# A change to a kernel

A Trainium2 kernel in raw Bass. Each change is traced through the code before it is run; then its result is given, and at the end why.

## The inputs

From the reference program:

~~~python
kernel_name = 'mk_sandwich_d1_jaxref_r4_2019e7'
~~~

The reference program's inputs, by name, type and shape:

~~~text
L0_attn_x: float32 [4, 1024, 512]
L0_attn_w_qkv: float32 [1536, 512]
L0_attn_b_qkv: float32 [1536]
L0_attn_w_out: float32 [512, 512]
L0_attn_b_out: float32 [512]
L0_ffn_router_weight: float32 [8, 512]
L0_ffn_gate_up_proj: float32 [8, 704, 512]
L0_ffn_down_proj: float32 [8, 512, 352]
L0_ffn_sh_gate_w: float32 [1408, 512]
L0_ffn_sh_up_w: float32 [1408, 512]
L0_ffn_sh_down_w: float32 [512, 1408]
L0_ffn_shared_gate_w: float32 [1, 512]
~~~

## The kernel

This version passes the check below. Parts that the changes do not touch are left out, as marked.

~~~python
import itertools
import math
from contextlib import ExitStack
import numpy as np
import concourse.bass as bass
from concourse import mybir
ALU = mybir.AluOpType
ACT = mybir.ActivationFunctionType
F32 = mybir.dt.float32
F32R = mybir.dt.float32r
I32 = mybir.dt.int32
AX = mybir.AxisListType
P = 128
D = 512
KT = D // P
HEADS, HD = 16, 32
GH = P // HD
G = HEADS // GH
TOK = 512
NC = TOK // P
NB = 8
SEQ = 1024
NCH = NB * NC
E, I_MOE, I_SH = 8, 352, 1408
NT = I_SH // P
NF = NB * NT
R = E + 1
EPS = 1e-5
RSQRT_GUESS = float(0x5F3759DF)
UNIT = 768
WGU, WDN = 2, 3
RAW = 3
NW = 16
WAS = 4
WAR = 2 * KT
RWW = KT * R
RWPAD = P - 2 * R
GT = 256
NG = (2 * NB * TOK + E * (GT - 1)) // GT
SUB = GT // P
SHORT = (8, 17, 26, 35)
SUBS = [1 if g in SHORT else SUB for g in range(NG)]
GROUP = [g for g in range(NG) for s in range(SUBS[g])]
PART = [s for g in range(NG) for s in range(SUBS[g])]
FULLS = [sum(n == SUB for n in SUBS[:g]) for g in range(NG + 1)]
NJ = len(GROUP)
NZ = NG // 3
ZROWS = NG * GT // NZ
GU = 2 * I_MOE
DT = 3
DROWS = (P, P, I_MOE - 2 * P)
XG = 8
SPLITS_PER_STEP = 4
FW = 16
LEAD = 8
FINALS_FROM, FINALS_TO = 4, 4
LAST = (NB - 1) * NC
FINAL_GROUPS = [range(q, min(q + 2 * NC, LAST)) for q in range(0, LAST, 2 * NC)] + [range(q, q + 2) for q in range(LAST, NCH, 2)]
FINAL_OF = {q: i for i, group in enumerate(FINAL_GROUPS) for q in group}
DX = D + 2
NY = 4
BEFORE = 7
INTERLEAVED = 62
BETWEEN_BLOCKS = 16
PERIOD, FILL_FROM = 44, 60
F_MOE = BEFORE * NT
PLACES = {
    "xin": (-24, -23.77, -23.55, -23.52,),
    "N1A": (1.77,),
    "N1B": (3,),
    "N1": (3.48, 4, 5.45, 6.45,),
    "T1": (5.2, 6.53, 7.2, 8.2,),
    "wa": (7.18, 7.36, 7.54, 7.72, 10.45, 10.01, 12.45, 13.45, 14.45, 15.45, 16.45, 18.77, 23.15, 23.3, 23.45, 23.2,),
    "QK": (10, 11, 12, 13.15, 14, 15, 16, 16.71,),
    "xr": (24, 24.3, 44.45, 44.67,),
    "Z": (16.22, 18.45, 20.6, 21.3, 25.39, 26.39, 28.54, 28.94, 33.63, 33.94, 36.79, 37.49, 41.99, 43.47, 44.92, 45.69,),
    "KT": (18, 27.12, 35.35, 42.69,),
    "S": (19, 20, 22.82, 23.75, 27.39, 27.94, 30.85, 30.94, 35.49, 36.49, 38.49, 39.49, 43.69, 44.69, 46.69, 47.69,),
    "V": (21.15, 21.85, 23.3, 23.85,),
    "IP": (22.07, 24.69, 29.48, 32.03, 37.88, 40.58, 46.23, 48.78,),
    "ST": (25, 32.53, 41.49, 49.32,),
    "OUT": (29.18, 35.39, 43.94, 50.69,),
    "LO": (36.6, 51,),
    "LN": (37.92, 53.57,),
    "L": (38.45, 53.52,),
    "LX": (39.49, 54.8,),
    "x1o": (39.67, 41.23, 52.1, 54.3,),
    "T2": (41.6, 42.6, 56, 56.74,),
    "xto": (58.7,),
    "R1": (58,),
    "R2": (59.41,),
    "SM1": (59.42,),
    "SM2": (60.46,),
    "SM3": (61.11,),
    "SM4": (62.49,),
    "CM": (62.12,),
    "RK": (64.43,),
    "sc": (59.36,),
    "PG": (66.47,),
    "W": (),
    "ws": (),
}
OPENING = {
    "xin": (0, 0, 0, 0,),
    "wa": (0, 0.1, 0.2, 0.3, 0.4, 0.5, 0.6, 0.7, 11, 12, 13, 14, 17, 18, 19, 20,),
    "W": (3.07, 3.17, 7.17, 8.17, 10.88, 11.32, 13.32, 14.32, 15.32, 16.32, 17.32, 18.17, 23.02, 23.17, 23.32, 23.47,),
    "ws": (3.07, 3.17, 7.17, 8.17, 10.88, 11.32, 13.32, 14.32, 15.32, 16.32, 17.32, 18.17, 23.02, 23.17, 23.32, 23.47,),
    "N1A": (1.77,),
    "N1B": (3,),
    "N1": (2.61, 3.16, 4.61, 5.61,),
    "T1": (4.47, 5.8, 6.47, 6.59,),
    "QK": (10.32, 11.32, 12.32, 13.47, 14.32, 15.32, 16.32, 17.03,),
    "Z": (16.22, 18.45, 20.6, 21.3, 25.39, 26.39, 28.54, 28.94, 34.49, 34.8, 37.65, 38.35, 42.17, 43.65, 45.1, 45.87,),
    "KT": (18, 27.12, 37.13, 42.87,),
    "S": (19, 20, 22, 23.75, 27.39, 27.94, 30.85, 30.94, 36.35, 37.35, 39.35, 40.35, 43.87, 44.87, 46.87, 47.87,),
    "V": (21.15, 21.85, 23.3, 23.85,),
    "IP": (21.6, 24.6, 29.39, 31.94, 39.04, 41.35, 46.32, 48.87,),
    "ST": (25, 32.94, 42.35, 49.87,),
    "OUT": (28.27, 35.39, 44.8, 50.87,),
}
ARGS = {"Z": (NC, G), "S": (NC, G), "IP": (NC, 2)}
def attention_offsets(a):
    s = []
    for kind, places in PLACES.items():
        if a == 0:
            places = OPENING.get(kind, places)
        if a == 0 and kind == "xto":
            continue
        shape = ARGS.get(kind, (len(places),) if len(places) > 1 else ())
        for args, at in zip(itertools.product(*(range(n) for n in shape)), places):
            s.append((at, (kind, a, *args)))
    if a == 0:
        for i in range(NZ):
            s.append((20 + 8 * (i // G) + i % G, ("zf", a, i)))
    return s
def ffn_parts(n):
    first = [("GA", n)]
    second = [("UP", n), ("SI", n)]
    third = []
    f, t = divmod(n, NT)
    if n % F_MOE:
        first.insert(0, ("HH", n - 1))
        first.insert(1, ("HL", n - 1))
    if n + 1 < NF:
        first.insert(0, ("SPL", n + 1, 0))
        second.insert(0, ("SPL", n + 1, 1))
        for half in range(2):
            u = 2 * (n + 1) + half + RAW
            if u < 2 * NF:
                (first, second)[half].insert(1, ("raw", u))
    if n % F_MOE:
        third += ffn_down(n - 1)
    if t == 0 and n != F_MOE:
        if f:
            first.insert(0, ("xti", f))
    return [first, second, third]
def ffn_last(n):
    return [("HH", n), ("HL", n)] + ffn_down(n)
def ffn_down(n):
    f, t = divmod(n, NT)
    out = [("DN", n)]
    if t == NT - 1:
        for c in range(NC):
            out += [("EV", f, c), ("sho", f, c)]
    return out
def split_plan():
    queue = [(kind, g, n) for g in range(1, NG) for kind, count in (("WG", KT), ("WD", DT)) for n in range(count)]
# ... lines 168 to 182 left out
    def split():
        if splits:
            kind, g, n = splits.pop(0)
            out.append((kind, g, n))
            if kind == "WG" and n == KT - 1 and g + 2 < NG:
                out.append(("rgu", g + 2))
            if kind == "WD" and n == DT - 1 and g + 1 < NG:
                out.append(("rdn", g + 1))
# ... lines 191 to 209 left out
SPLIT_PLAN = split_plan()
def final_chunk(q):
    return [("FX", q), ("fo", q)]
PASSES = {"T1": 2, "QK": 12, "V": 12, "KT": 2, "S": 4, "IP": 6, "ST": 4, "OUT": 12, "T2": 2, "R1": 12, "R2": 2, "RK": 1,
          "GA": 12, "UP": 12, "DN": 12}
def passes(pieces):
    return sum(PASSES.get(p[0], 0) for p in pieces)
def schedule():
# ... lines 218 to 261 left out
    cut = ends.index(("EV", BEFORE - 1, 2))
    start, tail = moe_step(0), moe_step(NJ)
# ... lines 264 to 266 left out
    after = [part for n in range(F_MOE, NF) for part in ffn_parts(n)]
    seq += tail[:1] + after[0] + tail[1:]
    after[0] = []
    queue = []
# ... lines 271 to 279 left out
    for i, part in enumerate(after):
        seq += [p for p in part if p[0] not in ("EV", "sho")]
        upto = max(0, (i - FINALS_FROM + 1) * len(queue) // (len(after) - FINALS_FROM - FINALS_TO))
        for p in queue[given:upto]:
            seq += p
        given = max(given, upto)
    for p in ffn_last(NF - 1):
        if p[0] not in ("EV", "sho"):
            seq += [p]
    for i, group in enumerate(FINAL_GROUPS):
        if group[0] >= LAST:
            seq += [("FA", q) for q in group] + [("FR", i)]
    for q in range(LAST, NCH):
        seq += [("FX", q), ("FY", q), ("fz", q)]
    return seq
PIECES = schedule()
PARTS = {"N1A": "V", "N1B": "V", "N1": "A", "W": "AV", "T1": "PAV", "QK": "PA", "V": "PV", "KT": "PV", "Z": "A", "S": "PV",
         "IP": "PAV", "ST": "PV", "OUT": "PV", "LO": "V", "LN": "A", "L": "V", "LX": "A", "T2": "PAV", "R1": "PA", "R2": "PV",
         "SM1": "AV", "SM2": "V", "SM3": "V", "SM4": "V", "CM": "V", "RK": "PV", "PG": "V", "SP": "V",
         "SPL": "AV", "GA": "P", "UP": "P", "SI": "AV", "HH": "A", "HL": "V", "DN": "P", "EV": "A",
         "WG": "AV", "WD": "AV", "GU": "P", "HT": "PAV", "XT": "PAV", "MS": "AV", "MD": "PA",
         "FA": "V", "FR": "V", "FX": "A", "FY": "V",
         "zf": "G", "xin": "S", "xr": "S", "ws": "S", "x1o": "G", "xto": "G", "sc": "G", "sho": "G", "xg": "G", "rgu": "G", "rdn": "G",
         "wa": "S", "raw": "S", "xti": "S", "yo": "G", "fl": "S", "fx": "S", "fz": "S", "fo": "G"}
ORDER = {e: [p for p in PIECES if e in PARTS[p[0]]] for e in "PAVSG"}
PLACE = {e: {p: i + 1 for i, p in enumerate(ORDER[e])} for e in "PAV"}
BANKED = [p for p in ORDER["P"] if p[0] in
          ("T1", "QK", "V", "KT", "S", "IP", "ST", "OUT", "T2", "R1", "R2", "RK")]
ALONE = sum(p in BANKED for p in ORDER["P"][:ORDER["P"].index(("GA", 0))])
BANK = {p: i % 8 if i < ALONE else 6 + i % 2 for i, p in enumerate(BANKED)}
def bank_before(piece):
    i = BANKED.index(piece)
    return next((p for p in reversed(BANKED[:i]) if BANK[p] == BANK[piece]), None)
def last_alone(bank):
    return next(p for p in reversed(BANKED[:ALONE]) if BANK[p] == bank)
def done(engine, *piece):
    return PLACE[engine][piece]
R_THR = 0
R_LE = R_THR + 16
R_GIDX = R_LE + E * E
R_PCOL = R_GIDX + NG
R_CODE = R_PCOL + 1
R_TRI = R_CODE + NG
R_SUM = R_TRI + P
R_W = R_SUM + R
def build(nc, x, w_att, w_ffn, w_gu, w_dn, w_router, b_qk, b_v, b_out, t_mask, t_dq, t_dk, t_lam, t_blk, t_ident,
# ... lines 326 to 328 left out
    xt_d = nc.dram_tensor("xt_scratch", [NB, 2, P, KT * TOK], F32, kind="Internal").ap()
    acc_d = nc.dram_tensor("ffn_out", [NB * TOK + GT, D], F32, kind="Internal").ap()
    ws_d = nc.dram_tensor("att_w_split", [NW, 2, P, D], F32, kind="Internal").ap()
    xs_d = nc.dram_tensor("x1_normed_by_expert", [NG * GT, DX], F32, kind="Internal").ap()
    wgu_d = w_gu.rearrange("e p n -> (e p) n")
    wdn_d = w_dn.rearrange("e p n -> (e p) n")
    with ExitStack() as ctx:
        def sb(name, shape, dt=F32, scope=ctx):
            return scope.enter_context(nc.sbuf_tensor(name, [P] + shape, dt))
        def sem(name):
            return ctx.enter_context(nc.semaphore(name))
# ... lines 340 to 346 left out
        ids = sb("token_id", [NCH + SUB], I32)
# ... lines 348 to 360 left out
        def ffn_small(scope, tag):
            hid = sb("hidden" + tag, [TOK], scope=scope)
            return (hid, hid, sb("hidden_hi" + tag, [TOK], F32R, scope=scope),
                    sb("hidden_lo" + tag, [TOK], F32R, scope=scope))
        phase1 = ExitStack()
# ... lines 366 to 377 left out
        wa_lo = sb("att_w_lo", [WAS, D], F32R, scope=phase1)
        xin = sb("x_in", [NC, D], scope=phase1)
        nst = sb("x_stats", [NC, 6], scope=phase1)
        nmv = sb("x_mean_var", [NC, 2], scope=phase1)
        nvs = sb("x_var_scaled", [4, NC], scope=phase1)
        nrstd, nrtmp = sb("x_rstd", [NC], scope=phase1), sb("x_rstd_tmp", [NC], scope=phase1)
        nshift = sb("x_shift", [NC], scope=phase1)
        pst, pmv = sb("pair_stats", [2, 6], scope=phase1), sb("pair_mean_var", [2, 2], scope=phase1)
        pvs, prtmp = sb("pair_var_scaled", [4, 2], scope=phase1), sb("pair_rstd_tmp", [2], scope=phase1)
        orstd, oshift = sb("projected_rstd", [2], scope=phase1), sb("projected_shift", [2], scope=phase1)
        lrstd, lshift = sb("x1_rstd", [2], scope=phase1), sb("x1_shift", [2], scope=phase1)
        xn2 = sb("x1_normed", [NC, DX], scope=phase1)
        xa_hi = sb("x_normedT_hi", [KT, TOK], F32R, scope=phase1)
        xa_lo = sb("x_normedT_lo", [KT, TOK], F32R, scope=phase1)
        xs_hi = sb("xT_staged_hi", [KT, TOK], F32R, scope=phase1)
        xs_lo = sb("xT_staged_lo", [KT, TOK], F32R, scope=phase1)
        qT = sb("qT", [G, TOK], scope=phase1)
        kT = sb("kT", [G, TOK], scope=phase1)
        v = sb("v", [NC, D], scope=phase1)
        qz = sb("q_one_head", [2, GH, P], scope=phase1)
        qd = sb("q_decayed", [G, P], scope=phase1)
        kd = sb("k_decayed", [D], scope=phase1)
# ... lines 400 to 412 left out
        before = sb("chosen_before", [NC + 1, E], scope=phase1)
        posE = sb("pos_by_expert", [NC, E], scope=phase1)
        posT = sb("pos_masked", [2, NC, E], scope=phase1)
        cnt, pages, new, cum, page_end, page_base, away, fresh, had, had_end = (sb(n, [E], scope=phase1) for n in (
            "count", "pages", "pages_new", "pages_cum", "page_end", "page_base", "page_away", "page_fresh", "pages_had",
            "pages_had_end"))
        total = sb("pages_total", [1], scope=phase1)
        owner, owner_new, later = (sb(n, [NG], scope=phase1) for n in ("page_owner", "page_owner_new", "page_later"))
        above = sb("count_above", [E, 16], scope=phase1)
        upto_new = sb("pages_new_upto", [E, E], scope=phase1)
        past = sb("page_past", [NG, E], scope=phase1)
        rw_raw = xn2[:, 1, 0:RWW].rearrange("p (k r) -> p k r", r=R)
        unused_row = [xn2[:, 2 + i, :] for i in range(SUB)]
        raw_flat = raw[:, :, :].rearrange("p r u -> p (r u)")
        def wa_raw(u):
            i = u % WAR
            if i < KT:
                return raw_flat[:, i * D:(i + 1) * D]
            return (shs if i < KT + 2 else o)[:, i % 2, :]
        phase1.close()
        phase2 = ExitStack()
        sgm = sb("moe_silu", [2, I_MOE], scope=phase2)
# ... lines 435 to 437 left out
        y = sb("moe_y", [NY, D], scope=phase2)
        xg = sb("moe_x", [XG, DX], scope=phase2)
        mx_hi = sb("moe_xT_hi", [2, KT, P], F32R, scope=phase2)
        mx_lo = sb("moe_xT_lo", [2, KT, P], F32R, scope=phase2)
        rgu = sb("moe_gu_raw", [2, KT * GU], scope=phase2)
        rdn = sb("moe_dn_raw", [DT * D], scope=phase2)
        gu_hi = sb("moe_gu_hi", [2, KT, GU], F32R, scope=phase2)
        gu_lo = sb("moe_gu_lo", [2, KT, GU], F32R, scope=phase2)
# ... lines 446 to 454 left out
        fvs = sb("fin_var_scaled", [4, NCH], scope=phase3)
        frstd, frtmp = sb("fin_rstd", [NCH], scope=phase3), sb("fin_rstd_tmp", [NCH], scope=phase3)
        fshift = sb("fin_shift", [NCH], scope=phase3)
        phase3.close()
        ps = ctx.enter_context(nc.psum_tensor("banks", [P, 8, D], F32))
# ... lines 460 to 463 left out
        mxt, mht = ps[:, 6, :], ps[:, 7, 0:DT * P]
        const_in, late_in = sem("const_in"), sem("late_const_in")
        const_v, const_a, const_p = sem("const_v"), sem("const_a"), sem("const_p")
        p_piece, a_piece, v_piece = sem("pe_piece"), sem("act_piece"), sem("dve_piece")
        v_step = sem("dve_step")
        x_in = [sem(f"x_in{i}") for i in range(NC)]
        xr_in = [sem(f"x_residual_in{i}") for i in range(2)]
        wr_in = [sem(f"att_w_raw_in{i}") for i in range(WAR)]
        ws_out = [sem(f"att_w_split_out{i}") for i in range(WAS)]
        wa_in = [sem(f"att_w_in{i}") for i in range(WAS)]
        x1_out = [sem(f"x1_out{i}") for i in range(2)]
        xt_out = sem("xT_out")
        xt_in = [sem(f"xT_in{k}") for k in range(KT)]
        xt_used = sem("xT_used")
        xs_zero, acc_zero, unused_id = sem("x1_by_expert_zero"), sem("ffn_out_zero"), sem("unused_row_id")
        second_weight = sem("second_weight")
        xs_out = [sem(f"x1_by_expert_out{i}") for i in range(NC)]
        sh_out = [sem(f"shared_out{i}") for i in range(2)]
        raw_in = [sem(f"raw_in{i}") for i in range(RAW)]
        xg_in = [sem(f"moe_x_in{i}") for i in range(XG)]
        rgu_in = [sem(f"moe_gu_in{i}") for i in range(2)]
        rdn_in = sem("moe_dn_in")
        y_out = [sem(f"moe_y_added{i}") for i in range(SUB)]
        fin_in = [sem(f"fin_in{i}") for i in range(FW)]
        fx1_in = [sem(f"fin_x1_in{c}") for c in range(NC)]
        last_down, last_stored = sem("last_down"), sem("last_stored")
        out_stored = [sem(f"out_stored{i}") for i in range(FW)]
        N_CONST, N_LATE = 3, 11
        def small(n):
            return small1 if n < F_MOE else small3
        def added(j):
            return y_out[PART[j]], 16 * ((FULLS if PART[j] else range(NG))[GROUP[j]] + 1)
        def pool_piece(pool, kind, *args):
            if kind == "zf":
                a, i = args
                pool.wait_ge(p_piece, done("P", "S", a, *divmod(i, G)))
                if i == 0:
                    pool.wait_ge(const_p, SUB)
                    pool.wait_ge(unused_id, SUB)
                    tail = acc_d[(NB - 1) * TOK:, :].rearrange("(n p) d -> p n d", p=P)
                    pool.dma_start(out=tail, in_=unused_row[0][:, 0:D].unsqueeze(1).to_broadcast([P, NC + SUB, D])).then_inc(acc_zero, 16)
                rows = xs_d[i * ZROWS:(i + 1) * ZROWS, :].rearrange("(n s p) d -> s p n d", p=P, s=SUB)
                for k in range(SUB):
                    pool.dma_start(out=rows[k], in_=unused_row[k].unsqueeze(1).to_broadcast([P, ZROWS // GT, DX])
                                   ).then_inc(xs_zero, 16)
            elif kind == "x1o":
                a, c = args
                pool.wait_ge(v_piece, done("V", "L", a, c // 2))
                pool.dma_start(out=out_d[NC * a + c], in_=x1[:, c % 2, :]).then_inc(x1_out[c % 2], 16)
            elif kind == "xto":
                a, = args
                pool.wait_ge(v_piece, done("V", "T2", a, NC - 1))
                pool.dma_start(out=xt_d[a, 0], in_=xs_hi[:, :, :].rearrange("p k t -> p (k t)").bitcast(F32)).then_inc(xt_out, 16)
                pool.dma_start(out=xt_d[a, 1], in_=xs_lo[:, :, :].rearrange("p k t -> p (k t)").bitcast(F32)).then_inc(xt_out, 16)
            elif kind == "sc":
                a, = args
                pool.wait_ge(v_piece, max(done("V", "RK", a), done("V", "SM4", a)))
                if a == 0:
                    pool.wait_ge(xs_zero, 16 * SUB * NZ)
                for k in range(2):
                    for c in range(NC):
                        pool.indirect_dma_start(
                            out=xs_d[:, :], out_offset=bass.IndirectOffsetOnAxis(ap=posi[:, NC * a + c, k:k + 1], axis=0),
                            in_=xn2[:, c, :], in_offset=None).then_inc(xs_out[c], 16)
                    if k == 0:
                        for c in range(NC):
                            pool.wait_ge(xs_out[c], 32 * a + 16)
                        pool.tensor_copy(xn2[:, :, D], cw2[:, :]).then_inc(second_weight, 1)
                        pool.wait_ge(second_weight, a + 1)
            elif kind == "sho":
                f, c = args
                pool.wait_ge(a_piece, done("A", "EV", f, c))
                pool.dma_start(out=acc_d[(NC * f + c) * P:(NC * f + c + 1) * P, :], in_=shs[:, c % 2, :]).then_inc(sh_out[c % 2], 16)
            elif kind == "xg":
                j, = args
                if j >= XG:
                    pool.wait_ge(*added(j - XG))
                pool.indirect_dma_start(
                    out=xg[:, j % XG, :], out_offset=None, in_=xs_d[:, :],
                    in_offset=bass.IndirectOffsetOnAxis(ap=xidx[:, GROUP[j], PART[j]:PART[j] + 1], axis=0)).then_inc(xg_in[j % XG], 16)
            elif kind == "rgu":
                g, = args
                if g == 0:
                    pool.wait_ge(a_piece, done("A", "SM1", NB - 1))
                    pool.wait_ge(xt_out, 32 * (NB - 1))
                    for c in range(NC):
                        pool.wait_ge(xs_out[c], 32 * NB)
                    for i in range(2):
                        pool.wait_ge(x1_out[i], 16 * NCH // 2)
                    pool.wait_ge(v_piece, done("V", "SP", 5))
                if g >= 2:
# ... lines 555 to 565 left out
            elif kind == "yo":
# ... lines 567 to 572 left out
                if j == 0:
                    pool.wait_ge(acc_zero, 16)
                    for i in range(2):
                        pool.wait_ge(sh_out[i], 16 * BEFORE * NC // 2)
# ... lines 577 to 585 left out
        def last_use(a, u):
            if u < 0:
                a, u = a - 1, u + NW
            return ("QK", a, u) if u < 8 else ("V" if u < 12 else "OUT", a, NC - 1)
        def w_landed(a, u):
            return 32 * ((a - 1) * (NW // WAS) + u // WAS + 1)
        def sp_piece(sp, kind, *args):
            if kind == "xin":
                a, c = args
                if a:
                    sp.wait_ge(p_piece, done("P", "T1", a - 1, c))
                sp.dma_start(out=xin[:, c, :], in_=x_d[a, c]).then_inc(x_in[c], 16)
            elif kind == "xr":
                a, c = args
                n = a * (NC // 2) + c // 2
                if n:
                    sp.wait_ge(x1_out[c % 2], 16 * n)
                    sp.wait_ge(a_piece, done("A", "LX", *divmod(n - 1, 2)))
                sp.dma_start(out=x1[:, c % 2, :], in_=x_d[a, c]).then_inc(xr_in[c % 2], 16)
            elif kind == "wa":
# ... lines 606 to 629 left out
            elif kind == "xti":
                f, = args
                sp.wait_ge(xt_out, 32 * f)
                for k in range(KT):
# ... lines 634 to 637 left out
                    for i, dst in ((0, xt_hi), (1, xt_lo)):
                        sp.dma_start(out=dst[:, k, :].bitcast(F32),
                                     in_=xt_d[f, i][:, k * TOK:(k + 1) * TOK]).then_inc(xt_in[k], 16)
            elif kind == "fl":
                q, = args
# ... lines 643 to 649 left out
            elif kind == "fx":
                c, = args
                if c == 0:
                    for i in range(2):
                        sp.wait_ge(x1_out[i], 16 * NCH // 2)
                sp.dma_start(out=fx1[:, c, :], in_=out_d[LAST + c]).then_inc(fx1_in[c], 16)
            elif kind == "fz":
# ... lines 657 to 659 left out
        def fin_in_count(q):
            return 16 * (q // FW + 1)
        def three(pe, out_ap, l_hi, l_lo, r_hi, r_lo, start, stop):
            pe.matmul(out_ap, l_hi, r_hi, start=start, stop=False)
            pe.matmul(out_ap, l_hi, r_lo, start=False, stop=False)
            return pe.matmul(out_ap, l_lo, r_hi, start=False, stop=stop)
        def bank_of(piece):
            return ps[:, BANK[piece], :]
        def pe_evicted(pe, old):
            if "A" in PARTS[old[0]]:
                pe.wait_ge(a_piece, done("A", *old))
            if "V" in PARTS[old[0]]:
                pe.wait_ge(v_piece, done("V", *old))
        def pe_bank(pe, piece):
            old = bank_before(piece)
            if old:
                pe_evicted(pe, old)
            return bank_of(piece)
        def x1T(a):
            return (xs_hi, xs_lo) if a else (xt_hi, xt_lo)
        def pe_attention(pe, piece):
            kind, a, *args = piece
            b = pe_bank(pe, piece)
            if kind in ("T1", "T2"):
                c, = args
                pe.wait_ge(a_piece, done("A", "N1", a, c) if kind == "T1" else done("A", "LX", a, c // 2))
                normed = xn2[:, c, 0:D] if kind == "T2" else xin[:, c, :]
                for k in range(KT):
# ... lines 688 to 742 left out
            elif kind == "OUT":
                c, = args
                if c == 0:
# ... lines 746 to 748 left out
                    else:
                        pe.wait_ge(v_piece, done("V", "W", a, 15))
                pe.wait_ge(v_piece, done("V", "IP", a, c, 1))
                for k in range(KT):
                    mm = three(pe, b, oT_hi[:, k, :], oT_lo[:, k, :], wa_hi[:, k, :], wa_lo[:, k, :],
                               k == 0, k == KT - 1)
            elif kind == "R1":
                pe.wait_ge(v_piece, done("V", "T2", a, NC - 1))
                for k in range(KT):
                    both = rw[:, k * 2 * R:k * 2 * R + P]
                    pe.matmul(b, both, x1T(a)[0][:, k, :], start=k == 0, stop=False)
                    mm = pe.matmul(b, both, x1T(a)[1][:, k, :], start=False, stop=k == KT - 1)
            elif kind == "R2":
                pe.wait_ge(a_piece, done("A", "R1", a))
                for c in range(NC):
                    mm = pe.matmul(b[:, c * R:(c + 1) * R], lgT[0:2 * R, c * P:(c + 1) * P],
                                   route[0:2 * R, R_SUM:R_SUM + R],
                                   start=True, stop=True)
            elif kind == "RK":
                pe.wait_ge(v_piece, done("V", "CM", a))
                pe.matmul(b[:, 0:(NC + 1) * E], ones[:, :], before[:, :, :].rearrange("p c e -> p (c e)"),
                          start=True, stop=False)
# ... lines 771 to 773 left out
        def pe_ffn(pe, kind, n):
            f, t = divmod(n, NT)
            if kind in ("GA", "UP"):
# ... lines 777 to 788 left out
                for k in range(KT):
# ... lines 790 to 792 left out
                    elif kind == "GA" and t == 0 and k == 0:
                        pe.wait_ge(v_piece, done("V", "T2", 0, NC - 1))
                    mm = three(pe, dst, wgu_hi[:, n % WGU, ks], wgu_lo[:, n % WGU, ks],
                               xt_hi[:, k, :], xt_lo[:, k, :], k == 0, k == KT - 1)
# ... lines 797 to 858 left out
        def chunked(b):
            return b.rearrange("p (k t) -> p k t", t=P)
        def act_attention(act, piece):
            kind, a, *args = piece
            if "P" in PARTS[kind]:
                b = bank_of(piece)
                act.wait_ge(p_piece, done("P", *piece))
            if kind in ("T1", "T2"):
                c, = args
                if a > (kind == "T2") and c == 0:
                    act.wait_ge(p_piece, done("P", *(("V", a - 1, NC - 1) if kind == "T1" else ("R1", a - 1))))
                    if kind == "T2":
                        act.wait_ge(xt_out, 32 * (a - 1))
                op = act.copy((xa_hi if kind == "T1" else x1T(a)[0])[:, :, c * P:(c + 1) * P], chunked(b))
            elif kind == "N1":
                c, = args
                act.wait_ge(v_piece, done("V", "N1B", a))
                op = act.activation(xin[:, c, :], xin[:, c, :], ACT.Identity, bias=nshift[:, c:c + 1],
                                    scale=nrstd[:, c:c + 1])
            elif kind == "LN":
                h, = args
                act.wait_ge(v_piece, done("V", "LO", a, h))
                for i in range(2):
                    op = act.activation(o[:, i, :], o[:, i, :], ACT.Identity, bias=oshift[:, i:i + 1],
                                        scale=orstd[:, i:i + 1])
            elif kind == "LX":
                h, = args
                act.wait_ge(v_piece, done("V", "L", a, h))
                if (a, h) == (0, 1):
                    act.wait_ge(acc_zero, 16)
                    act.wait_ge(xs_zero, 16 * SUB * NZ)
                for i in range(2):
                    if a:
                        act.wait_ge(xs_out[2 * h + i], 32 * a)
                    op = act.activation(xn2[:, 2 * h + i, 0:D], x1[:, i, :], ACT.Identity, bias=lshift[:, i:i + 1],
                                        scale=lrstd[:, i:i + 1])
            elif kind == "W":
                u, = args
                act.wait_ge(wr_in[u % WAR], 16 * (u // WAR + 1))
                if u >= WAS:
# ... lines 899 to 917 left out
            elif kind == "IP":
                c, half = args
                if half == 0 and c > 0:
                    act.wait_ge(p_piece, done("P", "OUT", a, c - 1))
                elif half == 0 and a:
                    act.wait_ge(p_piece, done("P", "OUT", a - 1, NC - 1))
                op = act.copy(oT_hi[:, 2 * half:2 * half + 2, :], chunked(b[:, 0:2 * P]))
            elif kind == "R1":
                op = act.copy(lgT[0:2 * R, :], b[0:2 * R, :])
            elif kind == "SM1":
                act.wait_ge(v_piece, done("V", "SM1", a))
                act.activation(sm["z"][:, :, :], lg[:, :, E:R], ACT.Exp, scale=-1.0)
                op = act.activation(sm["e"][:, :, :], sm["d"][:, :, :], ACT.Exp)
# ... lines 931 to 957 left out
        def act_evict(act, f, c):
            q = NC * f + c
            act.wait_ge(p_piece, done("P", "DN", f * NT + NT - 1))
            if q >= 2:
                act.wait_ge(sh_out[c % 2], 16 * (q // 2))
            act.wait_ge(v_piece, done("V", "SM4", f))
            act.activation(shs[:, c % 2, :], acc[:, c, :], ACT.Copy, scale=sig[:, q:q + 1]).then_inc(a_piece, 1)
        def act_moe(act, kind, i, *args):
# ... lines 966 to 998 left out
        def act_final(act, q):
            act.wait_ge(v_piece, done("V", "FR", FINAL_OF[q]))
            act.activation(fsh[:, q, :], fsh[:, q, :], ACT.Identity, bias=fshift[:, q:q + 1],
                           scale=frstd[:, q:q + 1]).then_inc(a_piece, 1)
        steps = [0]
        def chain(ve, op):
            steps[0] += 1
            op.then_inc(v_step, 1)
            ve.wait_ge(v_step, steps[0])
# ... lines 1008 to 1021 left out
        def normalisers(ve, mean_var, n, vs, y_, t, shift):
            rsqrt(ve, mean_var[:, :, 1], n, vs, y_, t)
            return ve.scalar_tensor_tensor(out=shift, in0=mean_var[:, :, 0], scalar=-1.0, in1=y_, op0=ALU.mult,
                                           op1=ALU.mult)
        def pair_stats(ve, src):
            for i in range(2):
                op = ve.bn_stats(pst[:, i, :], src[:, i, :])
            chain(ve, op)
            for i in range(2):
                op = ve.bn_aggr(pmv[:, i, :], pst[:, i, :])
            chain(ve, op)
        def wide(t):
            return t.to_broadcast([P, NC, E])
        def first_of_largest(ve, src, largest, onehot):
            chain(ve, ve.tensor_reduce(sm[largest][:, :, :], sm[src][:, :, :], AX.X, ALU.max))
            chain(ve, ve.tensor_tensor(sm["oh"][:, :, :], sm[src][:, :, :], wide(sm[largest][:, :, :]), ALU.is_equal))
            chain(ve, ve.tensor_tensor(sm["key"][:, :, :], sm["oh"][:, :, :],
                                       rank[:, :].unsqueeze(1).to_broadcast([P, NC, E]), ALU.mult))
            chain(ve, ve.tensor_reduce(sm["km"][:, :, :], sm["key"][:, :, :], AX.X, ALU.max))
            return ve.tensor_tensor(onehot, sm["key"][:, :, :], wide(sm["km"][:, :, :]), ALU.is_equal)
        def dve_short_pages(ve, stage):
# ... lines 1043 to 1050 left out
            def over(t):
                return t.unsqueeze(1).to_broadcast([P, NG, NG])
            def down(t):
                return t.unsqueeze(2).to_broadcast([P, NG, NG])
            if stage == 0:
                ve.wait_ge(v_piece, done("V", "PG", NB - 1))
                ve.tensor_scalar(page, gidx, 1.0 / GT, None, ALU.mult)
                ve.tensor_scalar(last_page[:, :], had_end[:, :], -float(GT), None, ALU.add)
# ... lines 1059 to 1097 left out
        def dve_attention(ve, piece):
# ... lines 1099 to 1107 left out
            elif kind == "N1B":
                ve.wait_ge(v_piece, done("V", "N1A", a))
                for c in range(NC):
                    op = ve.bn_aggr(nmv[:, c, :], nst[:, c, :])
# ... lines 1112 to 1126 left out
            elif kind == "V":
                if a:
                    ve.wait_ge(p_piece, done("P", "ST", a - 1, args[0]))
                op = ve.tensor_tensor(v[:, args[0], :], b, bv[:, :], ALU.add)
            elif kind == "KT":
# ... lines 1132 to 1155 left out
            elif kind == "LO":
                h, = args
                ve.wait_ge(v_piece, done("V", "OUT", a, 2 * h + 1))
                pair_stats(ve, o)
                op = normalisers(ve, pmv, 2, pvs[:, :, :], orstd[:, :], prtmp[:, :], oshift[:, :])
            elif kind == "L":
                h, = args
                n = 2 * a + h
                ve.wait_ge(a_piece, done("A", "LN", a, h))
                for i in range(2):
                    ve.wait_ge(xr_in[i], 16 * (n + 1))
# ... lines 1167 to 1169 left out
                if n:
                    ve.wait_ge(a_piece, done("A", "LX", *divmod(n - 1, 2)))
                op = normalisers(ve, pmv, 2, pvs[:, :, :], lrstd[:, :], prtmp[:, :], lshift[:, :])
            elif kind == "R2":
                op = ve.tensor_copy(lg[:, :, :], b[:, 0:NC * R].rearrange("p (c r) -> p c r", r=R))
            elif kind == "SM1":
                ve.wait_ge(v_piece, done("V", "R2", a))
                l8 = lg[:, :, 0:E]
                chain(ve, ve.tensor_reduce(sm["max"][:, :, :], l8, AX.X, ALU.max))
                op = ve.tensor_tensor(sm["d"][:, :, :], l8, wide(sm["max"][:, :, :]), ALU.subtract)
            elif kind == "SM2":
                ve.wait_ge(a_piece, done("A", "SM1", a))
                chain(ve, ve.tensor_reduce(sm["sum"][:, :, :], sm["e"][:, :, :], AX.X, ALU.add))
                chain(ve, ve.reciprocal(sm["rcp"][:, :, :], sm["sum"][:, :, :]))
                chain(ve, ve.tensor_tensor(sm["p"][:, :, :], sm["e"][:, :, :], wide(sm["rcp"][:, :, :]), ALU.mult))
                op = first_of_largest(ve, "p", "m1", oh[0][:, :, :])
            elif kind == "SM3":
                ve.wait_ge(v_piece, done("V", "SM2", a))
                chain(ve, ve.scalar_tensor_tensor(out=sm["d"][:, :, :], in0=oh[0][:, :, :], scalar=-4.0,
                                                  in1=sm["p"][:, :, :], op0=ALU.mult, op1=ALU.add))
                op = first_of_largest(ve, "d", "m2", oh[1][:, :, :])
            elif kind == "SM4":
                ve.wait_ge(v_piece, done("V", "SM3", a))
                chain(ve, ve.tensor_tensor(sm["s"][:, :, :], sm["m1"][:, :, :], sm["m2"][:, :, :], ALU.add))
                chain(ve, ve.reciprocal(sm["rs"][:, :, :], sm["s"][:, :, :]))
# ... lines 1195 to 1199 left out
            elif kind == "CM":
                ve.wait_ge(v_piece, done("V", "SM3", a))
                ve.tensor_tensor(chosen[:, :, :], oh[0][:, :, :], oh[1][:, :, :], ALU.add)
                if a:
# ... lines 1204 to 1240 left out
            elif kind == "PG":
                gidx = route[:, R_GIDX:R_GIDX + NG]
                pcol = route[:, R_PCOL:R_PCOL + 1]
                ve.wait_ge(v_piece, done("V", "RK", a))
                ve.tensor_scalar(later[:, :], gidx, total[:, 0:1], None, ALU.is_ge)
                ve.tensor_tensor(past[:, :, :], gidx.unsqueeze(2).to_broadcast([P, NG, E]),
# ... lines 1247 to 1300 left out
        def dve_final(ve, kind, i):
# ... lines 1302 to 1312 left out
            elif kind == "FR":
# ... lines 1314 to 1318 left out
                chain(ve, op)
                rsqrt(ve, fmv[:, own, 1], len(group), fvs[:, :, own], frstd[:, own], frtmp[:, own])
                op = ve.scalar_tensor_tensor(out=fshift[:, own], in0=fmv[:, own, 0], scalar=-1.0, in1=frstd[:, own],
                                             op0=ALU.mult, op1=ALU.mult)
# ... lines 1323 to 1328 left out
        ATT = ("N1A", "N1B", "N1", "W", "T1", "QK", "V", "KT", "Z", "S", "IP", "ST", "OUT", "LO", "LN", "L", "LX", "T2", "R1", "R2",
               "SM1", "SM2", "SM3", "SM4", "CM", "RK", "PG")
        FFN = ("SPL", "GA", "UP", "SI", "HH", "HL", "DN")
        MOE = ("WG", "WD", "GU", "HT", "XT", "MS", "MD")
        @block.sync
        def _(sp):
            for p in ORDER["S"]:
                sp_piece(sp, *p)
            for i in range(FW):
                sp.wait_ge(out_stored[i], 16 * len(range(i, LAST, FW)))
            sp.wait_ge(last_stored, 16 * NC)
        @block.gpsimd
        def _(pool):
            for i in range(SUB):
                pool.memset(unused_row[i], 0.0).then_inc(const_p, 1)
            pool.wait_ge(wr_in[WAR - 1], 16)
            pool.dma_start(out=xn2[:, 1, 0:RWW + RWPAD], in_=w_router).then_inc(late_in, 16)
            pool.dma_start(out=bv[:, :], in_=b_v.partition_broadcast(P)).then_inc(late_in, 16)
            pool.dma_start(out=bo[:, :], in_=b_out.partition_broadcast(P)).then_inc(late_in, 16)
            for dst, src in ((mask, t_mask), (dq, t_dq), (dk, t_dk), (lam, t_lam), (blk, t_blk), (rank, t_rank),
                             (route, t_route), (ids, t_ids)):
                pool.dma_start(out=dst[tuple([slice(None)] * len(dst.shape))], in_=src).then_inc(late_in, 16)
            for p in ORDER["G"]:
                pool_piece(pool, *p)
        @block.tensor
        def _(pe):
            pe.wait_ge(const_in, 16 * N_CONST)
            for p in ORDER["P"]:
                if p == ("R1", 0):
                    pe.wait_ge(const_v, 8)
                    pe.wait_ge(const_a, 1)
                if p[0] in ATT:
                    pe_attention(pe, p)
                elif p[0] in FFN:
                    pe_ffn(pe, *p)
                else:
                    pe_moe(pe, *p)
        @block.scalar
        def _(act):
            for dst, src in ((newton, t_newton), (ident, t_ident), (bqk, b_qk)):
                act.dma_start(out=dst[:, :], in_=src).then_inc(const_in, 16)
            act.wait_ge(const_v, 7)
            act.activation(qT[:, 0, 0:1], ones[:, 0:1], ACT.Identity, bias=ones[:, 0:1], scale=ones[:, 0:1])
            for p in ORDER["A"]:
                if p == ("QK", 0, 0):
                    act.wait_ge(const_in, 16 * N_CONST)
                elif p == ("LN", 0, 0):
                    act.wait_ge(late_in, 16 * N_LATE)
                    act.copy(rw[:, KT * 2 * R:], xn2[:, 1, RWW:RWW + RWPAD])
                    act.copy(rw_halves[:, :, 0, :], rw_raw).then_inc(const_a, 1)
                if p[0] in ATT:
                    act_attention(act, p)
                elif p[0] in FFN:
                    act_ffn(act, *p)
                elif p[0] in MOE:
                    act_moe(act, *p)
                elif p[0] == "EV":
                    act_evict(act, *p[1:])
                else:
                    act_final(act, *p[1:])
        @block.vector
        def _(ve):
            ve.memset(qz[:, :, :, :], 0.0).then_inc(const_v, 1)
            ve.memset(state[:, :, :], 0.0).then_inc(const_v, 1)
            ve.memset(ones[:, :], 1.0).then_inc(const_v, 1)
            for t in (had, had_end, total, owner):
                ve.memset(t[:, :], 0.0).then_inc(const_v, 1)
            late = next(p for p in ORDER["V"] if p[0] in ("V", "KT"))
            for p in ORDER["V"]:
                if p == ("N1B", 0):
                    ve.wait_ge(const_in, 16 * N_CONST)
                elif p == late:
                    ve.wait_ge(late_in, 16 * N_LATE)
                    ve.wait_ge(const_p, SUB)
                    for i in range(SUB):
                        ve.tensor_copy(unused_row[i][:, D + 1:DX].bitcast(I32), ids[:, NCH + i:NCH + i + 1]).then_inc(unused_id, 1)
                elif p == ("L", 0, 0):
                    ve.wait_ge(const_a, 1)
                    ve.tensor_tensor(rw_halves[:, :, 1, :], rw_raw, rw_halves[:, :, 0, :].bitcast(F32), ALU.subtract).then_inc(const_v, 1)
                if p[0] == "SP":
                    dve_short_pages(ve, p[1])
                elif p[0] in ATT:
                    dve_attention(ve, p)
                elif p[0] in FFN:
                    dve_ffn(ve, *p)
                elif p[0] in MOE:
                    dve_moe(ve, *p)
                else:
                    dve_final(ve, *p)
def decay_tables():
# ... lines 1419 to 1429 left out
    return {
# ... lines 1431 to 1436 left out
        "rank": np.tile(np.arange(E, 0, -1, dtype=f), (P, 1)),
        "newton": np.tile(np.array([64, -64, -16, -4], f), (P, 1)),
# ... lines 1439 to 1453 left out
def kernel(L0_attn_x, L0_attn_w_qkv, L0_attn_b_qkv, L0_attn_w_out, L0_attn_b_out, L0_ffn_router_weight,
# ... lines 1455 to 1458 left out
    A = np.asarray
# ... lines 1460 to 1463 left out
    def stationary(w):
        return w.reshape(NT, P, KT, P).transpose(0, 3, 2, 1).reshape(NT, P, D)
# ... lines 1466 to 1486 left out
    args = {n: nc.dram_tensor(n, list(a.shape), mybir.dt.from_np(a.dtype), kind="ExternalInput").ap()
            for n, a in arrays.items()}
    out = nc.dram_tensor("out", [NB * TOK, D], F32, kind="ExternalOutput").ap()
# ... lines 1490 to 1493 left out
~~~

## The check

Each version is built for the chip and then run in the instruction-level simulator with its race detector on. The run must end, and the outputs must be finite and agree with the reference within bounds. A version can fail by a data race, a semaphore race, a deadlock, NaN or inf, wrong values, a read of memory that it has not written, or a refusal by the build. The simulator fills memory that was never written with NaN and refuses most reads of bytes that still belong to an earlier tile.

## Change 1, to the kernel above

~~~diff
--- before.py
+++ after.py
@@ -44,12 +44,13 @@
 PART = [s for g in range(NG) for s in range(SUBS[g])]
 FULLS = [sum(n == SUB for n in SUBS[:g]) for g in range(NG + 1)]
 NJ = len(GROUP)
-NZ = NG // 3
-ZROWS = NG * GT // NZ
+PAGES = [min(NG, ((a + 1) * 2 * TOK + E * (GT - 1)) // GT) for a in range(NB)]
+FILLS = [range(q, min(q + 3, PAGES[0])) for q in range(0, PAGES[0], 3)]
 GU = 2 * I_MOE
 DT = 3
 DROWS = (P, P, I_MOE - 2 * P)
 XG = 8
+FILL_AT = 32
 SPLITS_PER_STEP = 4
 FW = 16
 LEAD = 8
@@ -66,20 +67,20 @@
 F_MOE = BEFORE * NT
 PLACES = {
     "xin": (-24, -23.77, -23.55, -23.52,),
-    "N1A": (1.77,),
-    "N1B": (3,),
+    "N1A": (0.74,),
+    "N1B": (2.06,),
     "N1": (3.48, 4, 5.45, 6.45,),
     "T1": (5.2, 6.53, 7.2, 8.2,),
-    "wa": (7.18, 7.36, 7.54, 7.72, 10.45, 10.01, 12.45, 13.45, 14.45, 15.45, 16.45, 18.77, 23.15, 23.3, 23.45, 23.2,),
+    "wa": (7.18, 7.36, 7.54, 7.72, 10.45, 10.01, 12.45, 13.45, 14.45, 15.45, 16.45, 18.05, 23.15, 23.3, 21.66, 23.2,),
     "QK": (10, 11, 12, 13.15, 14, 15, 16, 16.71,),
     "xr": (24, 24.3, 44.45, 44.67,),
-    "Z": (16.22, 18.45, 20.6, 21.3, 25.39, 26.39, 28.54, 28.94, 33.63, 33.94, 36.79, 37.49, 41.99, 43.47, 44.92, 45.69,),
-    "KT": (18, 27.12, 35.35, 42.69,),
-    "S": (19, 20, 22.82, 23.75, 27.39, 27.94, 30.85, 30.94, 35.49, 36.49, 38.49, 39.49, 43.69, 44.69, 46.69, 47.69,),
+    "Z": (16.16, 18.39, 20.54, 21.24, 25.39, 26.39, 28.54, 28.94, 33.63, 33.94, 36.79, 37.49, 41.99, 43.47, 44.92, 45.69,),
+    "KT": (19.11, 27.12, 35.35, 42.69,),
+    "S": (18.94, 19.94, 22.76, 23.69, 27.39, 27.94, 30.85, 30.94, 35.49, 36.49, 38.49, 39.49, 43.69, 44.69, 46.69, 47.69,),
     "V": (21.15, 21.85, 23.3, 23.85,),
-    "IP": (22.07, 24.69, 29.48, 32.03, 37.88, 40.58, 46.23, 48.78,),
-    "ST": (25, 32.53, 41.49, 49.32,),
-    "OUT": (29.18, 35.39, 43.94, 50.69,),
+    "IP": (22.01, 24.63, 29.48, 32.03, 37.88, 40.58, 46.23, 48.78,),
+    "ST": (24.94, 32.53, 41.49, 49.32,),
+    "OUT": (29.12, 35.39, 43.94, 50.75,),
     "LO": (36.6, 51,),
     "LN": (37.92, 53.57,),
     "L": (38.45, 53.52,),
@@ -92,10 +93,10 @@
     "SM1": (59.42,),
     "SM2": (60.46,),
     "SM3": (61.11,),
-    "SM4": (62.49,),
+    "SM4": (61.37,),
     "CM": (62.12,),
-    "RK": (64.43,),
-    "sc": (59.36,),
+    "RK": (64.2,),
+    "sc": (59.69,),
     "PG": (66.47,),
     "W": (),
     "ws": (),
@@ -103,20 +104,37 @@
 OPENING = {
     "xin": (0, 0, 0, 0,),
     "wa": (0, 0.1, 0.2, 0.3, 0.4, 0.5, 0.6, 0.7, 11, 12, 13, 14, 17, 18, 19, 20,),
-    "W": (3.07, 3.17, 7.17, 8.17, 10.88, 11.32, 13.32, 14.32, 15.32, 16.32, 17.32, 18.17, 23.02, 23.17, 23.32, 23.47,),
-    "ws": (3.07, 3.17, 7.17, 8.17, 10.88, 11.32, 13.32, 14.32, 15.32, 16.32, 17.32, 18.17, 23.02, 23.17, 23.32, 23.47,),
+    "W": (3.07, 3.17, 7.17, 8.17, 10.88, 11.32, 13.32, 14.32, 15.32, 16.32, 17.32, 18.17, 23.9, 24.7, 25.4, 26.4,),
+    "ws": (3.07, 3.17, 7.17, 8.17, 10.88, 11.32, 13.32, 14.32, 15.32, 16.32, 17.32, 18.17, 24.2, 25, 25.7, 26.7,),
     "N1A": (1.77,),
     "N1B": (3,),
     "N1": (2.61, 3.16, 4.61, 5.61,),
     "T1": (4.47, 5.8, 6.47, 6.59,),
     "QK": (10.32, 11.32, 12.32, 13.47, 14.32, 15.32, 16.32, 17.03,),
-    "Z": (16.22, 18.45, 20.6, 21.3, 25.39, 26.39, 28.54, 28.94, 34.49, 34.8, 37.65, 38.35, 42.17, 43.65, 45.1, 45.87,),
-    "KT": (18, 27.12, 37.13, 42.87,),
-    "S": (19, 20, 22, 23.75, 27.39, 27.94, 30.85, 30.94, 36.35, 37.35, 39.35, 40.35, 43.87, 44.87, 46.87, 47.87,),
+    "Z": (16.22, 18.45, 20.6, 21.3, 25.39, 26.39, 28.54, 28.94, 34.74, 35.05, 37.9, 38.6, 42.17, 43.65, 45.1, 45.87,),
+    "KT": (18, 27.12, 37.38, 42.87,),
+    "S": (19, 20, 22, 23.75, 27.39, 27.94, 30.85, 30.94, 36.6, 37.6, 39.6, 40.6, 43.87, 44.87, 46.87, 47.87,),
     "V": (21.15, 21.85, 23.3, 23.85,),
-    "IP": (21.6, 24.6, 29.39, 31.94, 39.04, 41.35, 46.32, 48.87,),
-    "ST": (25, 32.94, 42.35, 49.87,),
-    "OUT": (28.27, 35.39, 44.8, 50.87,),
+    "IP": (21.6, 24.6, 29.39, 31.94, 39.29, 41.6, 46.32, 48.87,),
+    "ST": (25, 32.94, 42.6, 49.87,),
+    "OUT": (28.27, 35.39, 45.05, 50.87,),
+    "xr": (24, 24.3, 44.45, 44.67,),
+    "LO": (36.6, 51,),
+    "LN": (37.92, 53.1,),
+    "L": (38.45, 53.05,),
+    "LX": (39.49, 54.33,),
+    "x1o": (39.67, 41.23, 51.63, 53.83,),
+    "T2": (41.6, 42.6, 55.53, 56.27,),
+    "R1": (57.53,),
+    "R2": (58.94,),
+    "SM1": (58.95,),
+    "SM2": (59.99,),
+    "SM3": (60.64,),
+    "SM4": (62.02,),
+    "CM": (61.65,),
+    "RK": (63.96,),
+    "sc": (58.89,),
+    "PG": (66.55,),
 }
 ARGS = {"Z": (NC, G), "S": (NC, G), "IP": (NC, 2)}
 def attention_offsets(a):
@@ -130,8 +148,11 @@
         for args, at in zip(itertools.product(*(range(n) for n in shape)), places):
             s.append((at, (kind, a, *args)))
     if a == 0:
-        for i in range(NZ):
-            s.append((20 + 8 * (i // G) + i % G, ("zf", a, i)))
+        for i in range(len(FILLS)):
+            s.append((20 + 4 * i, ("zf", a, i)))
+    else:
+        for i in range(PAGES[a] - PAGES[a - 1]):
+            s.append((FILL_AT + 4 * i, ("zl", a, i)))
     return s
 def ffn_parts(n):
     first = [("GA", n)]
@@ -299,7 +320,7 @@
          "SPL": "AV", "GA": "P", "UP": "P", "SI": "AV", "HH": "A", "HL": "V", "DN": "P", "EV": "A",
          "WG": "AV", "WD": "AV", "GU": "P", "HT": "PAV", "XT": "PAV", "MS": "AV", "MD": "PA",
          "FA": "V", "FR": "V", "FX": "A", "FY": "V",
-         "zf": "G", "xin": "S", "xr": "S", "ws": "S", "x1o": "G", "xto": "G", "sc": "G", "sho": "G", "xg": "G", "rgu": "G", "rdn": "G",
+         "zf": "G", "zl": "G", "xin": "S", "xr": "S", "ws": "S", "x1o": "G", "xto": "G", "sc": "G", "sho": "G", "xg": "G", "rgu": "G", "rdn": "G",
          "wa": "S", "raw": "S", "xti": "S", "yo": "G", "fl": "S", "fx": "S", "fz": "S", "fo": "G"}
 ORDER = {e: [p for p in PIECES if e in PARTS[p[0]]] for e in "PAVSG"}
 PLACE = {e: {p: i + 1 for i, p in enumerate(ORDER[e])} for e in "PAV"}
@@ -387,6 +408,7 @@
         orstd, oshift = sb("projected_rstd", [2], scope=phase1), sb("projected_shift", [2], scope=phase1)
         lrstd, lshift = sb("x1_rstd", [2], scope=phase1), sb("x1_shift", [2], scope=phase1)
         xn2 = sb("x1_normed", [NC, DX], scope=phase1)
+        unused_row = sb("unused_row", [DX + SUB - 1], scope=phase1)
         xa_hi = sb("x_normedT_hi", [KT, TOK], F32R, scope=phase1)
         xa_lo = sb("x_normedT_lo", [KT, TOK], F32R, scope=phase1)
         xs_hi = sb("xT_staged_hi", [KT, TOK], F32R, scope=phase1)
@@ -422,7 +444,6 @@
         upto_new = sb("pages_new_upto", [E, E], scope=phase1)
         past = sb("page_past", [NG, E], scope=phase1)
         rw_raw = xn2[:, 1, 0:RWW].rearrange("p (k r) -> p k r", r=R)
-        unused_row = [xn2[:, 2 + i, :] for i in range(SUB)]
         raw_flat = raw[:, :, :].rearrange("p r u -> p (r u)")
         def wa_raw(u):
             i = u % WAR
@@ -475,7 +496,7 @@
         xt_out = sem("xT_out")
         xt_in = [sem(f"xT_in{k}") for k in range(KT)]
         xt_used = sem("xT_used")
-        xs_zero, acc_zero, unused_id = sem("x1_by_expert_zero"), sem("ffn_out_zero"), sem("unused_row_id")
+        xs_filled, xs_filled_later, acc_zero, unused_id = sem("x1_by_expert_filled"), sem("x1_by_expert_filled_later"), sem("ffn_out_zero"), sem("unused_row_id")
         second_weight = sem("second_weight")
         xs_out = [sem(f"x1_by_expert_out{i}") for i in range(NC)]
         sh_out = [sem(f"shared_out{i}") for i in range(2)]
@@ -493,19 +514,23 @@
             return small1 if n < F_MOE else small3
         def added(j):
             return y_out[PART[j]], 16 * ((FULLS if PART[j] else range(NG))[GROUP[j]] + 1)
+        def fill_pages(pool, first, count, signal):
+            rows = xs_d[first * GT:(first + count) * GT, :].rearrange("(n s p) d -> s p n d", p=P, s=SUB)
+            for k in range(SUB):
+                pool.dma_start(out=rows[k], in_=unused_row[:, k:k + DX].unsqueeze(1).to_broadcast([P, count, DX])).then_inc(signal, 16)
         def pool_piece(pool, kind, *args):
             if kind == "zf":
                 a, i = args
                 pool.wait_ge(p_piece, done("P", "S", a, *divmod(i, G)))
                 if i == 0:
-                    pool.wait_ge(const_p, SUB)
-                    pool.wait_ge(unused_id, SUB)
+                    pool.wait_ge(const_p, 1)
+                    pool.wait_ge(unused_id, 1)
                     tail = acc_d[(NB - 1) * TOK:, :].rearrange("(n p) d -> p n d", p=P)
-                    pool.dma_start(out=tail, in_=unused_row[0][:, 0:D].unsqueeze(1).to_broadcast([P, NC + SUB, D])).then_inc(acc_zero, 16)
-                rows = xs_d[i * ZROWS:(i + 1) * ZROWS, :].rearrange("(n s p) d -> s p n d", p=P, s=SUB)
-                for k in range(SUB):
-                    pool.dma_start(out=rows[k], in_=unused_row[k].unsqueeze(1).to_broadcast([P, ZROWS // GT, DX])
-                                   ).then_inc(xs_zero, 16)
+                    pool.dma_start(out=tail, in_=unused_row[:, 0:D].unsqueeze(1).to_broadcast([P, NC + SUB, D])).then_inc(acc_zero, 16)
+                fill_pages(pool, FILLS[i][0], len(FILLS[i]), xs_filled)
+            elif kind == "zl":
+                a, i = args
+                fill_pages(pool, PAGES[a - 1] + i, 1, xs_filled_later)
             elif kind == "x1o":
                 a, c = args
                 pool.wait_ge(v_piece, done("V", "L", a, c // 2))
@@ -519,7 +544,9 @@
                 a, = args
                 pool.wait_ge(v_piece, max(done("V", "RK", a), done("V", "SM4", a)))
                 if a == 0:
-                    pool.wait_ge(xs_zero, 16 * SUB * NZ)
+                    pool.wait_ge(xs_filled, 16 * SUB * len(FILLS))
+                else:
+                    pool.wait_ge(xs_filled_later, 16 * SUB * (PAGES[a] - PAGES[0]))
                 for k in range(2):
                     for c in range(NC):
                         pool.indirect_dma_start(
@@ -884,9 +911,6 @@
             elif kind == "LX":
                 h, = args
                 act.wait_ge(v_piece, done("V", "L", a, h))
-                if (a, h) == (0, 1):
-                    act.wait_ge(acc_zero, 16)
-                    act.wait_ge(xs_zero, 16 * SUB * NZ)
                 for i in range(2):
                     if a:
                         act.wait_ge(xs_out[2 * h + i], 32 * a)
@@ -1339,8 +1363,7 @@
             sp.wait_ge(last_stored, 16 * NC)
         @block.gpsimd
         def _(pool):
-            for i in range(SUB):
-                pool.memset(unused_row[i], 0.0).then_inc(const_p, 1)
+            pool.memset(unused_row[:, :], 0.0).then_inc(const_p, 1)
             pool.wait_ge(wr_in[WAR - 1], 16)
             pool.dma_start(out=xn2[:, 1, 0:RWW + RWPAD], in_=w_router).then_inc(late_in, 16)
             pool.dma_start(out=bv[:, :], in_=b_v.partition_broadcast(P)).then_inc(late_in, 16)
@@ -1399,9 +1422,8 @@
                     ve.wait_ge(const_in, 16 * N_CONST)
                 elif p == late:
                     ve.wait_ge(late_in, 16 * N_LATE)
-                    ve.wait_ge(const_p, SUB)
-                    for i in range(SUB):
-                        ve.tensor_copy(unused_row[i][:, D + 1:DX].bitcast(I32), ids[:, NCH + i:NCH + i + 1]).then_inc(unused_id, 1)
+                    ve.wait_ge(const_p, 1)
+                    ve.tensor_copy(unused_row[:, D + 1:D + 1 + SUB].bitcast(I32), ids[:, NCH:NCH + SUB]).then_inc(unused_id, 1)
                 elif p == ("L", 0, 0):
                     ve.wait_ge(const_a, 1)
                     ve.tensor_tensor(rw_halves[:, :, 1, :], rw_raw, rw_halves[:, :, 0, :].bitcast(F32), ALU.subtract).then_inc(const_v, 1)
~~~

### Trace

1. The diff, in order.
- `NZ`/`ZROWS` become `PAGES` and `FILLS`; `FILL_AT = 32` is new.
- `PLACES`: N1A/N1B, `wa` entries 11 and 14, Z/KT/S/IP/ST/OUT, SM4, RK and sc move.
- `OPENING`: W and ws 12..15 move later, several attention entries shift, and the tail from xr to PG gets its own entries.
- `attention_offsets`: fewer `zf`, new `zl` for a >= 1; `zl` goes to queue G.
- `unused_row` becomes its own SBUF tensor of 515 words, no longer a view of `xn2` chunks 2 and 3.
- `xs_zero` becomes `xs_filled` and `xs_filled_later`; `fill_pages` is new; `sc` waits change.
- `LX` (0,1) loses its waits on `acc_zero` and `xs_zero`.
- There is one memset (`const_p` 1) and one two-column id copy (`unused_id` 1).

2. Page counts. NG = 10232 // 256 = 39. PAGES[0] = 3064 // 256 = 11, then 15, 19, ..., 39. FILLS are [0,3), [3,6), [6,9), [9,11): four. Each later block adds 4 pages: 11 + 7·4 = 39, so every row of `xs_d` is written once. Can block a scatter beyond PAGES[a]? The experts' rounded-up page counts sum to at most (1024(a+1) + 8·255) / 256, which floors to PAGES[a]. Pages already owned are counted too. The bound holds if pages are handed out in order; most lines of RK and PG are left out, but `total` and `cum` carry that meaning.

3. The overlapping row. Window k=0 is columns 0..513: data 0..511 zero, weight column 512 zero, id column 513. Window k=1 is columns 1..514: data 1..512 zero, weight is column 513, id is column 514. Does an id in the weight slot hurt? It is a small int32 seen as fp32, a subnormal if ids stay near 4096. The row's x is all zero, so silu(0)·0 and the down product are 0, and the scaled result is 0. The memset covers all 515 words before `const_p`; the copy to 513..514 follows `ve.wait_ge(const_p, 1)` and its [P,2] shapes agree. The `acc_d` tail reads columns 0..511 into 6·128 = 768 rows, all zero.

4. Semaphores. `xs_filled` gets 4·2·16 = 128, and `sc` 0 waits for 16·2·4 = 128. `xs_filled_later` at a=1 gets 4·2·16 = 128 and the wait is 128; at a=4 both are 512; at a=7 both are 896. Can a later fill supply part of an earlier count? With period 44, `sc`(a) sits at 44a+59.69 and `zl`(a+1) at 44a+76..88, later on Pool; `zl`(a) at 44a+32..44 precedes `sc`(a). Each wait takes the full total issued so far, so no partial sum can meet it.

5. DRAM order. `zl`(a) may run beside scatters of block a-1. Those rows lie below PAGES[a-1]·256, and the fill starts exactly there. The scatter of block a waits for its fills. Rows are disjoint or ordered.

6. Removed LX waits. They protected `xn2` chunks 2 and 3 while DMAs read them as `unused_row`. Those bytes are no longer a DMA source for fills, so LX has nothing to wait for there. The router load uses chunk 1, still ordered by `late_in` and the L/LX chain.

7. The new tensor lies in phase 1, and phase 2 reuses its space. Are all reads of it finished? `rgu` 0 waits for `xs_out` 32·NB, and Pool passed all fill waits before those scatters. The `acc_zero` DMA also reads `unused_row`, and its explicit wait is now only `if j == 0: pool.wait_ge(acc_zero, 16)` in `yo`, after phase 2 buffers have been written. Is anything else ordering that read? It is issued on Pool before the fills. By the Trainium skill's page on DMA, an SWDGE transfer posts on all 16 engines, and the semaphore write on an engine lands only after every earlier write of that engine. Each engine's full `xs_filled` share therefore follows its share of the `acc_d` writes, hence their reads. So the chain `acc_d` DMA, fills, `xs_filled`, `sc`, `xs_out`, `rgu` 0 holds on the chip. Whether the detector credits it is not visible.

8. Shifted layout. Everything after `xn2` moves by about 2 KiB. `rgu` 0 waits for SM1 of the last block, SP 5, all `xt_out` (32·7), `xs_out` and `x1_out`; that covers the tensors of phase 1 other than `small1`, whatever overlaps whatever. The space total cannot be formed, and growth is about 2 KiB.

9. `wa` 14 at 21.66 waits for V(a,3) on the PE at 23.85, so SP stalls earlier. Could a `raw` load behind it be needed before V(a,3)? A `raw` issued in part n is `u = 2(n+1)+half+3`, used first by SPL(n+2,1) in the next part, about 5 units on if 11 parts fill 44. The stall is 2.2 units. `xti` is taken to come near phase 16, before it; its place was not counted. The placing lines of `schedule` are left out, but the margin is clear. `wa` 11 at 18.05 needs QK 7 at 16.71, already earlier.

10. `sc` (59.69) waits for RK (64.2). For RK's own data ACT's last contribution is SM1 at 59.42, before it in later blocks; whether pieces queued ahead of RK wait for ACT was not traced. The window shrinks from 5.07 to 4.51, so fewer `sho` pieces sit behind the wait.

11. Other moves. SM4 now precedes CM in later blocks; both follow SM3. Its writes to `xn2` are after LX, which waited `xs_out` 32a. S precedes KT, which feeds ST, still later. W 12..15 end at 26.4, before OUT at 28.27, and V(0,3) at 23.85 is already past. In `zf` i, S(0,0,i) for i = 0..3 lies at 19..23.75 against 20..32. Banks are recomputed from the order.

12. Weighing. No certain fault was found. The riskiest new access is the `acc_d` tail DMA's read of `unused_row`, whose own semaphore is seen late; it is closed by `pool.wait_ge(xs_filled, 16 * SUB * len(FILLS))` with the engine order of SWDGE writes. A detector that demands its own wait would report a data race. The forecast is a pass, with that race as the main alternative.

Verdict before the run: it passes the check (chance of passing: 66 in 100).

### Result

The version passed the check. It also gave the right result on a Trainium2 chip.

## Why change 1 passed

A near version failed with a data race:

~~~text
RaceCondition: Single-core race (core 0)
READ(ffn_out) without proper synchronization with prior op WRITE(ffn_out) that updates moe_y_added0 to 592, but this READ only waited on moe_y_added0 >= 576. Both are SDMA packets (numbered per (queue, engine) ring, over the whole run, in the order their producers registered them): prior is packet #401 on SWDGE queue 0 (qPoolDynamic) engine 7; current is packet #403 on SWDGE queue 0 (qPoolDynamic) engine 7: same ring (engine 7), but no packet from #401 up to (not including) #403 carries DMB, and a bit on the later packet itself orders nothing before it. Remedy: DMB on the earlier packet (or on [cut]
[cut]
~~~

From that version to this one (the hunks that bear on the fault; 5 others are left out):

~~~diff
--- before.py
+++ after.py
@@ -392,5 +409,5 @@
         lrstd, lshift = sb("x1_rstd", [2], scope=phase1), sb("x1_shift", [2], scope=phase1)
         xn2 = sb("x1_normed", [NC, DX], scope=phase1)
-        unused_row = sb("unused_row", [DX], scope=phase1)
+        unused_row = sb("unused_row", [DX + SUB - 1], scope=phase1)
         xa_hi = sb("x_normedT_hi", [KT, TOK], F32R, scope=phase1)
         xa_lo = sb("x_normedT_lo", [KT, TOK], F32R, scope=phase1)
@@ -499,6 +516,7 @@
             return y_out[PART[j]], 16 * ((FULLS if PART[j] else range(NG))[GROUP[j]] + 1)
         def fill_pages(pool, first, count, signal):
-            rows = xs_d[first * GT:(first + count) * GT, :].rearrange("(n p) d -> p n d", p=P)
-            pool.dma_start(out=rows, in_=unused_row[:, :].unsqueeze(1).to_broadcast([P, count * SUB, DX])).then_inc(signal, 16)
+            rows = xs_d[first * GT:(first + count) * GT, :].rearrange("(n s p) d -> s p n d", p=P, s=SUB)
+            for k in range(SUB):
+                pool.dma_start(out=rows[k], in_=unused_row[:, k:k + DX].unsqueeze(1).to_broadcast([P, count, DX])).then_inc(signal, 16)
         def pool_piece(pool, kind, *args):
             if kind == "zf":
@@ -527,7 +545,7 @@
                 pool.wait_ge(v_piece, max(done("V", "RK", a), done("V", "SM4", a)))
                 if a == 0:
-                    pool.wait_ge(xs_filled, 16 * len(FILLS))
+                    pool.wait_ge(xs_filled, 16 * SUB * len(FILLS))
                 else:
-                    pool.wait_ge(xs_filled_later, 16 * (PAGES[a] - PAGES[0]))
+                    pool.wait_ge(xs_filled_later, 16 * SUB * (PAGES[a] - PAGES[0]))
                 for k in range(2):
                     for c in range(NC):
@@ -1406,5 +1424,5 @@
                     ve.wait_ge(late_in, 16 * N_LATE)
                     ve.wait_ge(const_p, 1)
-                    ve.tensor_copy(unused_row[:, D + 1:DX].bitcast(I32), ids[:, NCH:NCH + 1]).then_inc(unused_id, 1)
+                    ve.tensor_copy(unused_row[:, D + 1:D + 1 + SUB].bitcast(I32), ids[:, NCH:NCH + SUB]).then_inc(unused_id, 1)
                 elif p == ("L", 0, 0):
                     ve.wait_ge(const_a, 1)
~~~

The easiest place to break was the token id carried by filler rows. `yo` adds a sub-group's result into `acc_d`, and `y_out[PART[j]]` counts each part separately. The two parts of a page may therefore overlap in flight only if they name different rows, filler rows included.

This version keeps that. `fill_pages` sends window `unused_row[:, k:k + DX]` to part k, and `ids[:, NCH:NCH + SUB]` fills columns 513 and 514. Part 0 carries the first spare id and part 1 the second. `acc_d` has `GT` = 256 = 2·128 spare rows for them; the id values and the body of `yo` are left out.

The near version held one id and broadcast it to `count * SUB` sub-rows, so both parts named the same spare rows. Its message fits: 592 = 16·37 is group 36, part 0. The read waited only for 576 = 16·36, and is likely the add of group 36, part 1. The two packets share a ring.

The deciding rule comes from the skill page on DMA and agrees with the message: one ring does not order a DMA's read or write after an earlier DMA's write, and an accumulate reads its destination and writes later, so it must wait for the earlier DMA's semaphore. The passing kernel before the change had two rows, each with its own id. The near version on a chip: not run. Its spare rows likely receive only zeros.

The trace in hindsight. The forecast was right.

Step 3 came nearest: it found id columns 513 and 514 and cleared the id in the weight slot. It never asked why the parts need different ids, so the risk of two adds meeting in one `acc_d` row stayed untested. Step 12 named another access as riskiest.

Recounted and sound: 11 to 39 pages, 128, 512 and 896, and windows of 5.07 and 4.51.

The result settles step 7's doubt about the detector and step 8's about space. It shows no deadlock from step 9's stall.

Steps 2, 4, 9 and 10 lean on left-out lines of RK/PG, `schedule` and `sp_piece`; "if 11 parts fill 44" and "near phase 16" are guesses.

To carry over. When filler rows of a scatter-add are merged or rebuilt, check which destination row each filler names, and that adds counted on separate semaphores never share one without a wait between them, even if they add only zeros.
